# A change to a kernel

A Trainium2 kernel in raw Bass. Each change is traced through the code before it is run; then its result is given, and at the end why.

## The inputs

From the reference program:

~~~python
kernel_name = 'mk_gnn_resnorm_d4_gnn_r8_260f5a'
~~~

The reference program's inputs, by name, type and shape:

~~~text
x: float32 [1250, 512]
src: int32 [21250]
dst: int32 [21250]
edge_attr_4: float32 [21250, 4]
edge_attr_8: float32 [21250, 8]
L0_gnn_W_gat: float32 [512, 512]
L0_gnn_att_src: float32 [8, 64]
L0_gnn_att_dst: float32 [8, 64]
L0_gnn_gat_bias: float32 [512]
L0_gnn_bn_gamma: float32 [512]
L0_gnn_bn_beta: float32 [512]
L0_gnn_W_skip: float32 [512, 512]
L0_gnn_b_skip: float32 [512]
L1_gnn_W_up0: float32 [128, 128]
L1_gnn_W_up1: float32 [128, 128]
L1_gnn_W_mlp1: float32 [8, 64]
L1_gnn_W_mlp2: float32 [64, 64]
L1_gnn_W_mlp3: float32 [64, 64]
L1_gnn_W_mlp4: float32 [64, 512]
L1_gnn_W_out0: float32 [256, 128]
L1_gnn_W_out1: float32 [256, 128]
L2_gnn_W: float32 [512, 512]
L2_gnn_a: float32 [1024, 1]
L2_gnn_base_w: float32 [512, 512]
L2_gnn_spline_w: float32 [512, 512, 8]
L3_gnn_w: float32 [512, 1024]
~~~

## The kernel

This version passes the check below. Parts that the changes do not touch are left out, as marked.

~~~python
import numpy as np
import concourse.bass as bass
from concourse import mybir
from contextlib import ExitStack
N, D, E = 1250, 512, 21250
H, C = 8, 64
MUL, HID = 128, 64
NP, NB = 125, 10
KT = D // 128
EC = E // NP
GT = 4
GS = GT * 128
# ... lines 13 to 22 left out
NSPL = 8
STEP = 2.0 / 5
KAPPA = (1.0 / 6.0) ** (1.0 / 3.0)
# ... lines 26 to 32 left out
HALF = N // 2 + 1
HROWS = 4
SPAN = 2 * HALF
# ... lines 36 to 45 left out
HB = NB // 2
assert E + NDB * 127 <= NT * 128 and G % 4 == 0
assert NP * NB == N and NP * EC == E and ROUNDS * SB == EC and ROUNDS % 2 == 1
class Chain:
    def __init__(self, eng, sem):
        self.eng, self.sem, self.n, self.i, self.per, self.at = eng, sem, 0, None, 0, 0
    def link(self, ins):
        ins.then_inc(self.sem, 1)
        self.at += 1
        if self.i is None:
            self.n, self.at = self.n + self.at, 0
            self.eng.wait_ge(self.sem, self.n)
        else:
            self.eng.wait_ge(self.sem, self.i * self.per + (self.n + self.at))
# ... lines 60 to 63 left out
    def enter(self, i, per):
        self.i, self.per, self.at = i, per, 0
    def leave(self, times):
        assert self.at == self.per, (self.at, self.per)
        self.n += times * self.per
        self.i, self.at = None, 0
def build(nc, a, out):
# ... lines 71 to 73 left out
    bf16, f16, u16 = mybir.dt.bfloat16, mybir.dt.float16, mybir.dt.uint16
# ... lines 75 to 78 left out
    with ctx:
        def sb(name, shape, dt=f32):
            return ctx.enter_context(nc.sbuf_tensor(name, shape, dt))
# ... lines 82 to 86 left out
        as_rows = dram("as_rows", (2 * H, N))
        uv_rows = dram("uv_rows", (2 * H, N))
        den_rows = dram("den_rows", (H, N))
        rec_rows = dram("rec_rows", (H, N))
# ... lines 91 to 97 stand in the diff
        gcol = sb("gcol", [NDB, 1])
        w64 = sb("w64", [NDB, 4])
        ind = sb("ind", [NDB, G // 2, TP])
        sel_r = sb("sel_r", [128, 2 * H])
# ... lines 102 to 105 left out
        ident = sb("ident", [128, 128])
# ... lines 107 to 113 left out
        mv = sb("mv", [NP, NB, 2])
        bst = sb("bst", [NP, NB, 6])
        rstd = sb("rstd", [NP, NB])
# ... lines 117 to 119 left out
        def at(off, shape, dt=f32):
            size = int(np.prod(shape[1:]))
            words = size if dt in (f32, f32r, i32, u32) else (size + 1) // 2
            assert off + words <= ARENA
            v = arena[:shape[0], off:off + words]
            if dt != f32:
                v = v.bitcast(dt)
            if len(shape) == 3:
                v = v.rearrange("p (a b) -> p a b", a=shape[1])
            if len(shape) == 4:
                v = v.rearrange("p (a b c) -> p a b c", a=shape[1], b=shape[2])
            return v
        PS = ctx.enter_context(nc.psum_tensor("PS", [128, 8, 512], f32))
# ... lines 133 to 211 left out
        ring = at(10240, [128, 2 * GT, D])
        xT1 = at(14336, [128, KT, N])
        xup_st = at(19500, [NP, 2, D])
# ... lines 215 to 229 left out
        w_l2, w2T = at(26976, [128, KT, D]), at(20600, [128, KT, D])
        expw = sb("expw", [1, 1])
        a2r, a2 = sb("a2r", [2 * KT, 128]), sb("a2", [128, 2, KT])
        xT2 = at(20480, [128, KT, N])
# ... lines 234 to 253 stand in the diff
        s_asb_free = sem("s_asb_free")
        s_asb_in0 = sem("s_asb_in0")
        s_asb_in1 = sem("s_asb_in1")
        s_basis_ok = sem("s_basis_ok")
# ... lines 258 to 271 left out
        s_cslot_ok = sem("s_cslot_ok")
# ... lines 273 to 300 left out
        s_l2_cp = sem("s_l2_cp")
        s_ln_sd = sem("s_ln_sd")
# ... lines 303 to 324 left out
        s_psum_ok = sem("s_psum_ok")
# ... lines 326 to 333 left out
        s_sa_ok = sem("s_sa_ok")
# ... lines 335 to 339 left out
        s_silu_ok = sem("s_silu_ok")
# ... lines 341 to 346 left out
        s_sp_free = sem("s_sp_free")
        s_sq2_ok = sem("s_sq2_ok")
        s_st_ok = sem("s_st_ok")
        s_st_ps = sem("s_st_ps")
        s_sv_ok = sem("s_sv_ok")
# ... lines 352 to 370 left out
        s_wl2_in = sem("s_wl2_in")
        s_wl3_in = sem("s_wl3_in")
        s_small_in = sem("s_small_in")
        s_r4_cp = sem("s_r4_cp")
        s_wsp_in0 = sem("s_wsp_in0")
        s_wsp_in1 = sem("s_wsp_in1")
        s_x_in = sem("s_x_in")
        s_x_in1 = sem("s_x_in1")
        s_x_ok = sem("s_x_ok")
# ... lines 380 to 383 left out
        s_xt3_cp = sem("s_xt3_cp")
        s_xt3_ps = sem("s_xt3_ps")
# ... lines 386 to 393 left out
        s_y2_cp = sem("s_y2_cp")
        s_y3_cp = sem("s_y3_cp")
        s_y3_ps = sem("s_y3_ps")
        s_z_cp = sem("s_z_cp")
        s_z_ps = sem("s_z_ps")
# ... lines 399 to 427 left out
        mm_no = {key: k + 1 for k, key in enumerate(products_in_order())}
        silu_no = {key: k + 1 for k, key in enumerate(silus_in_order())}
        def hid2(n):
# ... lines 431 to 436 stand in the diff
        def _(sp):
            sp.dma_start(dsti, a["dst"].rearrange("(p e) -> p e", p=NP)).then_inc(s_dst_in, 16)
            sp.dma_start(srci, a["src"].rearrange("(p e) -> p e", p=NP)).then_inc(s_rec_in, 16)
            sp.dma_start(a4, a["edge_attr_4"].rearrange("(p e) k -> p e k", p=NP)).then_inc(s_rec_in, 16)
            sp.dma_start(a8, a["edge_attr_8"].rearrange("(p e) k -> p e k", p=NP)).then_inc(s_rec_in, 16)
            sp.dma_start(x_sb[:, HB:, :], a["x"].rearrange("(b p) n -> p b n", p=NP)[:, HB:, :]).then_inc(s_x_in1, 16)
# ... lines 443 to 452 left out
            sp.dma_start(w_skip, kview(a["L0_gnn_W_skip"])).then_inc(s_small_in, 16)
# ... lines 454 to 466 left out
            def load_row(h):
                if h >= HROWS + 2:
                    sp.wait_ge(s_asb_free, h + 1)
                sp.dma_start(as_b[:, h % 2, :], as_rows[h:h + 1, :].to_broadcast([NP, N])).then_inc(s_asb_in0 if h % 2 == 0 else s_asb_in1, 16)
# ... lines 471 to 485 left out
            for q in range(2):
                sp.dma_start(UV[:, 1, q, :], uv_rows[1 + q * H:2 + q * H, :].to_broadcast([NP, N])).then_inc(s_uv_in1, 16)
# ... lines 488 to 498 left out
            sp.dma_start(w_o0, kview(a["L1_gnn_W_out0"])).then_inc(s_w1_in, 16)
            sp.dma_start(w_o1, kview(a["L1_gnn_W_out1"])).then_inc(s_w1_in, 16)
            sp.dma_start(w_l2, kview(a["L2_gnn_W"])).then_inc(s_wl2_in, 16)
            sp.dma_start(a2r[:], a["L2_gnn_a"].rearrange("(r p) k -> r (p k)", p=128)).then_inc(s_wl2_in, 16)
# ... lines 503 to 505 left out
            def load_h3(pair, par):
                sp.dma_start(h3[:, par, :], h3_rows[bass.ds(pair, 1), :, :].rearrange("q p n -> (q p) n"))\
                  .then_inc(s_h3_in0 if par == 0 else s_h3_in1, 16)
            def load_recs(pair, par):
                sp.dma_start(gld[:, par, :], recs.rearrange("(p i t) k -> i p (t k)", i=NDG, t=TP)
                             [bass.ds(pair, 1), :, :].rearrange("i p k -> (i p) k"))\
# ... lines 512 to 515 left out
            with sp.Fori(0, G // 4 - 1) as i:
                for par in range(2):
                    sp.wait_ge(s_gidx_ok, i * 2 + (par + 1))
                    load_recs(i * 2 + (par + 2), par)
                    sp.wait_ge(s_tpw_ps, i * (2 * TP) + TP * (par + 1))
# ... lines 521 to 539 stand in the diff
            sp.wait_ge(s_out_done, 16 * NB)
        @block.gpsimd
        def _(pool):
            pool.memset(upper[:], 1.0)
            pool.memset(ident[:], 0.0)
# ... lines 545 to 562 left out
            pool.iota(cen[:], pattern=[[1, NSPL]], base=0, channel_multiplier=0, allow_small_or_imprecise_dtypes=True)
# ... lines 564 to 579 left out
            with pool.Fori(0, H // 2 - 1) as i:
                pool.wait_ge(s_head_free, i * 2 + 4)
                pool.nop(nofuse=True)
                for q in range(2):
                    pool.dma_start(den_rows[bass.ds(i * 2 + q, 1), :], drow[q * C:q * C + 1, :]).then_inc(s_den_io, 16)
                pool.wait_ge(s_den_io, i * 96 + 32)
                pool.nop(nofuse=True)
                pool.dma_start(dcol[:], den_rows[bass.ds(i * 2, 2), :].rearrange("h (p j) -> p h j", p=NP)).then_inc(s_den_io, 16)
                pool.wait_ge(s_rrow_ok, i + 1)
                pool.nop(nofuse=True)
                pool.dma_start(rec_rows[bass.ds(i * 2, 2), :].rearrange("h (p j) -> p h j", p=NP), rcol[:]).then_inc(s_den_io, 16)
# ... lines 591 to 593 left out
                for q in range(2):
                    pool.dma_start(rrow[q * C:(q + 1) * C, :], rec_rows[bass.ds(i * 2 + q, 1), :].to_broadcast([C, N]))\
# ... lines 596 to 600 left out
            with pool.Fori(0, G // 4) as i:
                for par in range(2):
# ... lines 603 to 611 left out
                    for m in range(TP):
                        if m % 2 == 0:
                            pool.wait_ge(s_prod_ok, i * (2 * TP) + (TP * par + m + 2))
                            pool.nop(nofuse=True)
# ... lines 616 to 622 stand in the diff
        def _(pe):
            t = nc.tensor
            def transposes(src, ready, done, copied, banks, copied0=0):
                for b in range(NB):
# ... lines 627 to 630 left out
                    for k in range(KT):
                        ins = t.transpose(PS[:, banks[b % 2], k * 128:k * 128 + NP], src(b, k), ident[:NP, :NP])
                    ins.then_inc(done, 1)
            def node_product(lhs, rhs, nk, done, copied, banks, cols=D):
                for b in range(NB):
                    if b >= 2:
                        pe.wait_ge(copied, b - 1)
                    for k in range(nk):
                        ins = t.matmul(PS[:NP, banks[b % 2], 0:cols], lhs(b, k), rhs(k), start=(k == 0), stop=(k == nk - 1))
                    ins.then_inc(done, 1)
            def blk_of(v):
                return lambda b, k: v[:, k, b * NP:(b + 1) * NP]
            def uv_transposes(src, nr, done, b0):
                for b in range(NB):
                    ins = t.transpose(PS[:nr, b0 + b // 4, (b % 4) * NP:(b % 4 + 1) * NP], src[:, b, 0:nr], ident[:NP, :NP])
                ins.then_inc(done, 1)
# ... lines 647 to 671 left out
            def node_block(b, w, done, copied):
# ... lines 673 to 676 left out
                ins.then_inc(done, 1)
            def quad_rows(w, xt, q, bank, done):
# ... lines 679 to 682 left out
                ins.then_inc(done, 1)
# ... lines 684 to 883 left out
            def x1_transposes(b):
                pe.wait_ge(s_x_ok, b + 1)
# ... lines 886 to 908 left out
            for b in range(NB + 3):
                if b == 5:
                    pe.wait_ge(s_wl2_in, 32)
                    t.transpose(PS[:, 1, 0:2 * KT], a2r[:], ident[:2 * KT, :2 * KT]).then_inc(s_wt_ps, 1)
# ... lines 913 to 965 left out
            def x2_transposes(b):
                pe.wait_ge(s_x_ok, NB + b + 1)
# ... lines 968 to 1016 left out
            def agg_part(w, b0, k):
                for q in range(3):
                    n0, n1 = q * 512, min(N, (q + 1) * 512)
                    ins = t.matmul(PS[:, b0 + q, 0:n1 - n0], w, P50[:, k, n0:n1], start=(k == 0), stop=(k == NB - 1))
                return ins
            def x_feat(k, f):
                return x_sb[:, k, f * 128:(f + 1) * 128]
# ... lines 1024 to 1029 left out
            def all_parts(f, b0):
                for k in range(NB):
                    ins = agg_part(x_feat(k, f), b0, k)
                ins.then_inc(s_l2_agg, 1)
            pe.wait_ge(s_l2_cp, 1)
            pe.wait_ge(s_psum_ok, NB - 1)
            for q in range(3):
                n0, n1 = q * 512, min(N, (q + 1) * 512)
                ins = t.matmul(PS[:, q, 0:n1 - n0], ones[:NP, 0:128], Psum[:, n0:n1], start=True, stop=True)
            ins.then_inc(s_l2_agg, 1)
            pe.wait_ge(s_l2_cp, 2)
# ... lines 1041 to 1093 stand in the diff
                    ins = t.matmul(PS[:NP, b % 2, :], cnt50[:, k, b * NP:(b + 1) * NP], z_sb[:, k, :],
                                   start=(k == 0), stop=(k == NB - 1))
                ins.then_inc(s_y3_ps, 1)
        @block.scalar
        def _(act):
            A = nc.scalar.activation
            act.dma_start(x_sb[:, 0:HB, :], a["x"].rearrange("(b p) n -> p b n", p=NP)[:, 0:HB, :]).then_inc(s_x_in, 16)
            act.dma_start(w_gat, kview(a["L0_gnn_W_gat"])).then_inc(s_w0_in, 16)
            def ln_sqrt(layer, b):
                act.wait_ge(s_ln_var, (layer - 1) * NB + b + 1)
                A(rstd[:, b:b + 1], mv[:, b, 1:2], ACT.Sqrt, bias=epsc[:NP, :]).then_inc(s_ln_sd, 1)
            def evac_T(dst, done, copied, banks, layer=0, then=None):
                if layer:
                    ln_sqrt(layer, 0)
                for b in range(NB):
                    if layer and b + 1 < NB:
                        ln_sqrt(layer, b + 1)
                    act.wait_ge(done, b + 1)
                    A(dst[:, :, b * NP:(b + 1) * NP],
                      PS[:, banks[b % 2], :].rearrange("p (k n) -> p k n", k=KT)[:, :, 0:NP], ACT.Copy).then_inc(copied, 1)
                    if then and b >= 1:
                        then(b - 1)
                if then:
                    then(NB - 1)
            def evac_uv(dst, nr, b0, ok, done):
                act.wait_ge(done, 1)
# ... lines 1120 to 1131 left out
            def gat_out(b):
                act.wait_ge(s_h_ps, b + 1)
                A(h_sb[:, b, :], PS[:NP, 6 + b % 2, :], ACT.Copy).then_inc(s_h_cp, 1)
            def w_transposed(c):
                act.wait_ge(s_wt_ps, c + 1)
                A(wgT[:, c, :], PS[:, 2 + c % 2, :], ACT.Copy).then_inc(s_wa_cp, 1)
            for b in range(NB):
                act.wait_ge(s_xt_ps, b + 1)
                A(xT[:, :, b * NP:(b + 1) * NP],
                  PS[:, 4 + b % 2, :].rearrange("p (k n) -> p k n", k=KT)[:, :, 0:NP], ACT.Copy).then_inc(s_xt_cp, 1)
# ... lines 1142 to 1147 left out
            A(wa[:, :, 0:2 * H], PS[:, 2, 0:KT * 2 * H].rearrange("p (k n) -> p k n", k=KT), ACT.Copy).then_inc(s_wa_cp, 1)
            for b in range(HB, NB - 2):
                gat_out(b)
            def quad_out(q, bank):
                n0, n1 = q * 512, min(N, (q + 1) * 512)
                act.wait_ge(s_r4_ps, q + 1)
                A(rows4[:, n0:n1], PS[:NP, bank, 0:n1 - n0], ACT.Copy).then_inc(s_r4_cp, 1)
            def rows_out(q):
                n0, n1 = q * 512, min(N, (q + 1) * 512)
                act.wait_ge(s_rows_ps, q + 1)
                A(rows16[:, n0:n1], PS[:2 * H, 2 + q % 2, 0:n1 - n0], ACT.Copy).then_inc(s_rows_cp, 1)
# ... lines 1159 to 1172 left out
            def counts_out(n):
# ... lines 1174 to 1177 left out
                A(cnt_ev[:, n % 3, :], psv, ACT.Copy).then_inc(s_cnt_left, 1)
            def skip_out(b):
                act.wait_ge(s_skip_ps, b + 1)
                A(x_sb[:, b, :], PS[:NP, 6 + b % 2, :], ACT.Copy).then_inc(s_skip_cp, 1)
            for n in range(NPAIR):
                counts_out(n)
                if n == 1:
                    act.wait_ge(s_cols_ps, 1)
                    A(sc[:].rearrange("p b n -> p (b n)"), PS[:NP, 6, 0:NB * 2 * H], ACT.Copy).then_inc(s_cols_cp, 1)
# ... lines 1187 to 1189 left out
            for b in range(NB):
                for q in range(3):
                    u, j0, j1 = 3 * b + q, 4 * q, min(NB, 4 * q + 4)
                    act.wait_ge(s_cntt_ps, u + 1)
                    A(cnt_s[:, j0:j1, b * NP:(b + 1) * NP],
                      PS[:NP, 6 + u % 2, 0:(j1 - j0) * NP].rearrange("p (j n) -> p j n", n=NP), ACT.Copy).then_inc(s_cnts_cp, 1)
# ... lines 1196 to 1202 left out
            def feat_in(blk):
# ... lines 1204 to 1207 left out
                A(fT[:, blk % 2, 0:w], PS[:, 0, 0:w], ACT.Copy).then_inc(s_ft_cp, 1)
            def silu1(n):
                w = width(n // 4) * 128
                act.wait_ge(s_mlp_ps, max(mm_no[1, n], mm_no[2, n - 4] if n >= 4 else 0))
                A(hid1[:, n % 4, 0:w], PS[:, n % 4, 0:w], ACT.Silu, scale=sc0).then_inc(s_hid_ok, 1)
            def silu2(n):
                w = width(n // 4) * 128
                act.wait_ge(s_mlp_ps, max(mm_no[2, n], mm_no[3, n - 4] if n >= 4 else 0))
                A(hid2(n)[:, 0:w], PS[:, 4 + n % 2, 0:w], ACT.Silu, scale=sc1).then_inc(s_hid_ok, 1)
            def silu3(n):
# ... lines 1218 to 1221 left out
                A(hid3[:, n % 4, 0:w], PS[:, 6 + n % 2, 0:w], ACT.Silu, scale=sc1).then_inc(s_hid_ok, 1)
# ... lines 1223 to 1240 left out
            def rows_in(dst, n):
                for q in range(2):
                    for c in range(3):
                        n0, n1 = c * 4 * NP, min(N, (c + 1) * 4 * NP)
                        act.wait_ge(s_uvt2_ps, n + 3 * q + c + 1)
                        A(dst[:, q, n0:n1], PS[:NP, 3 * q + c, 0:n1 - n0], ACT.Copy).then_inc(s_uv2_in, 1)
# ... lines 1247 to 1253 left out
            act.sem_inc(s_mlp_done, 2)
# ... lines 1255 to 1298 left out
            def xup_out(b):
# ... lines 1300 to 1302 left out
                A(xup_st[:, b % 2, :], PS[:NP, 2 + b % 2, :], ACT.Copy, scale=float(MUL) ** -0.5).then_inc(s_xup_cp, 1)
                if b == 3:
                    act.wait_ge(s_wt_ps, KT + 2)
                    A(a2[:].rearrange("p q t -> p (q t)"), PS[:, 1, 0:2 * KT], ACT.Copy).then_inc(s_wa_cp, 1)
                if 4 <= b < 4 + KT:
                    act.wait_ge(s_wt_ps, KT + (b - 4) + 3)
                    A(w2T[:, b - 4, :], PS[:, b % 2, :], ACT.Copy).then_inc(s_wa_cp, 1)
            evac_T(xT1, s_xt1_ps, s_xt1_cp, (4, 5), 1, xup_out)
            act.wait_ge(s_wt_ps, 2 * KT + 3)
            A(wa2[:, :, 0:2], PS[:, 5, 0:KT * 2].rearrange("p (k n) -> p k n", k=KT), ACT.Copy).then_inc(s_wa_cp, 1)
            act.wait_ge(s_w1_in, 16 * 6)
            A(w_o0[:, 1, :], w_o0[:, 1, :], ACT.Copy, scale=3.0 ** -0.5).then_inc(s_wo_ok, 1)
# ... lines 1315 to 1327 left out
            def x2_in(b):
                act.wait_ge(s_xt2_ps, b + 1)
                A(xT2[:, :, b * NP:(b + 1) * NP],
                  PS[:, 6 + b % 2, :].rearrange("p (k n) -> p k n", k=KT)[:, :, 0:NP], ACT.Copy).then_inc(s_xt2_cp, 1)
            m5 = msgT.rearrange("p (h j) (b n) -> p h j b n", h=2, n=DB)
            def msg_in(b):
                for h in range(2):
                    act.wait_ge(s_mt_ps, 2 * b + h + 1)
                    A(m5[:, h, :, 4 * b:4 * b + 4, :].rearrange("p j b n -> p b j n"),
                      PS[:, 2 * (b % 2) + h, :].rearrange("p (b j n) -> p b j n", b=4, n=DB), ACT.Copy).then_inc(s_mt_cp, 1)
            for b in range(NB):
                msg_in(b)
                if b >= 1:
                    ln_sqrt(2, b - 1)
                if b >= 3:
                    x2_in(b - 3)
            ln_sqrt(2, NB - 1)
            for b in range(NB - 3, NB):
                x2_in(b)
            for q in range(3):
                n0, n1 = q * 512, min(N, (q + 1) * 512)
                act.wait_ge(s_r4_ps, 4 + q)
                A(rows4b[:, n0:n1], PS[:, q, 0:n1 - n0], ACT.Copy).then_inc(s_r4_cp, 1)
            for q in range(3):
                n0, n1 = q * 512, min(N, (q + 1) * 512)
                act.wait_ge(s_st_ps, q + 1)
                A(st_b[:, n0:n1], PS[:NP, 3 + q, 0:n1 - n0], ACT.Copy).then_inc(s_st_ok, 1)
            act.wait_ge(s_cols2_ps, 1)
            A(sc[:, :, 0:2], PS[:NP, 6, 0:NB * 2].rearrange("p (b n) -> p b n", n=2), ACT.Copy).then_inc(s_cols2_cp, 1)
            rows_in(UV2, 6)
            for k in range(NB):
                act.wait_ge(s_t2_ok, k + 1)
# ... lines 1360 to 1376 stand in the diff
                        A(as3(sv), av, ACT.Abs, scale=KAPPA / STEP, bias=cslot[:, par:par + 1]).then_inc(s_sv_ok, 1)
                        act.wait_ge(s_sa_ok, i * 4 + (16 * half + 2 * par + 1))
                        A(sa2, sa, ACT.Square).then_inc(s_sq2_ok, 1)
                        act.wait_ge(s_sa_ok, i * 4 + (16 * half + 2 * par + 2))
# ... lines 1381 to 1388 stand in the diff
        def _(dve):
            v = nc.vector
            ch = Chain(dve, s_dve_chain)
            link = ch.link
# ... lines 1393 to 1406 left out
            v.tensor_tensor(tot_e[:, 1:NDB], cum_e[:, 1:NDB, EC - 1], cum_e[:, 0:NDB - 1, EC - 1], ALU.subtract).then_inc(s_tot_ok, 1)
# ... lines 1408 to 1458 left out
            v.tensor_tensor(tot[:, 1:NBK], cum_k[:, 1:NBK, EC - 1], cum_k[:, 0:NBK - 1, EC - 1], ALU.subtract).then_inc(s_tot_ok, 1)
# ... lines 1460 to 1485 left out
            for j in range(ROUNDS):
# ... lines 1487 to 1497 left out
                v.tensor_tensor(lane_src[:, rs], lane_oh[:, rs], of_pairs(src_f, 128), ALU.mult).then_inc(s_sort_ok, 1)
# ... lines 1499 to 1523 left out
            def dst_onehots(w):
                if w >= 2:
                    dve.wait_ge(s_cnt_ps, WP * (w - 1))
                v.tensor_tensor(oh_dst[:, w % 2 * WP:(w % 2 + 1) * WP],
                                iota2[:, 0:2 * NP].rearrange("p (c t) -> p c t", t=2).unsqueeze(1).to_broadcast([128, WP, NP, 2]),
                                srt_d[:, 2 * WP * w:2 * WP * (w + 1)].rearrange("p (a t) -> p a t", t=2).unsqueeze(2)
                                .to_broadcast([128, WP, NP, 2]), ALU.is_equal).then_inc(s_oha_ok, 1)
# ... lines 1531 to 1574 left out
            for h in range(H):
# ... lines 1576 to 1588 left out
                if h == 1:
                    dve.wait_ge(s_cnts_cp, 3 * NB)
                    dve.sem_inc(s_max_stage, 1)
# ... lines 1592 to 1604 left out
            dve.sem_inc(s_uv_ok, 1)
            dve.sem_inc(s_uv_free, 2)
            dve.sem_inc(s_head_free, 2)
            dve.sem_inc(s_norm_ok, 1)
            dve.sem_inc(s_pv_done, WR)
            dve.wait_ge(s_uv2_in, 6)
            dve.wait_ge(s_mlp_done, 1)
            dve.sem_inc(s_uv_in0, 32)
            def t_tile(dst, U, V, cc, ok):
                v.scalar_tensor_tensor(dst, U, cc, V, ALU.add, ALU.max).then_inc(ok, 1)
            def p_tile(dst, e, cm, ok):
                v.scalar_tensor_tensor(dst, e, 1.0, cm, ALU.min, ALU.mult).then_inc(ok, 1)
# ... lines 1617 to 1623 left out
            def recip_columns(i):
                dve.wait_ge(s_den_io, i * 96 + 48)
                v.reciprocal(rcol[:], dcol[:]).then_inc(s_rrow_ok, 1)
            def recip_rows(i):
                dve.wait_ge(s_head_free, i * 2 + 4)
                v.reciprocal(rrow, rrow).then_inc(s_rrow_ok, 1)
                dve.wait_ge(s_rrow_ok, H // 2)
            def normalise(i):
                o_i = OT[:, bass.ds(i, 1), :].rearrange("p a n -> p (a n)")
                v.tensor_tensor(o_i, o_i, rrow, ALU.mult).then_inc(s_norm_ok, 1)
            def dve_head(h, i, par, last=False, rec=None):
                for sblk in range(NB):
# ... lines 1636 to 1641 left out
                    if sblk + LEAD == NB:
                        dve.wait_ge(s_t_ok, h * NB + NB)
                        dve.sem_inc(s_uv_free, 1)
# ... lines 1645 to 1683 left out
            def ln_stats(b):
                link(v.bn_stats(bst[:, b, :], x_sb[:, b, :]))
                v.bn_aggr(mv[:, b, :], bst[:, b, :]).then_inc(s_ln_var, 1)
            def layernorm(layer, add, had=0):
                n0 = (layer - 1) * NB
                for b in range(NB + 1):
                    if had <= b < NB:
                        add(b)
                        ln_stats(b)
                    if b >= 1:
                        dve.wait_ge(s_ln_sd, n0 + b)
                        link(v.reciprocal(rstd[:, b - 1:b], rstd[:, b - 1:b]))
                        v.tensor_scalar(x_sb[:, b - 1, :], x_sb[:, b - 1, :], mv[:, b - 1, 0:1], rstd[:, b - 1:b],
                                        ALU.subtract, ALU.mult).then_inc(s_x_ok, 1)
                dve.wait_ge(s_x_ok, n0 + NB)
            def add1(b):
                dve.wait_ge(s_o_ps, b + 1)
                v.tensor_tensor(x_sb[:, b, :], x_sb[:, b, :], PS[:NP, 6 + b % 2, :], ALU.add).then_inc(s_o_cp, 1)
# ... lines 1702 to 1705 left out
            dve.sem_inc(s_prod_ok, TP)
            dve.sem_inc(s_scat_done, 4)
            dve.sem_inc(s_sel_ok, 2 * TP)
            dve.sem_inc(s_gsum_ok, 4)
            def products(m, par, n, n_pair, n_gath):
# ... lines 1711 to 1713 left out
                if m % 4 == 0:
                    dve.wait_ge(s_sel_ok, n + (2 * TP - 4))
                    dl = gslot[:, par, :].rearrange("p (t k) -> p t k", k=RW)[:, m:m + 4, R_DL:R_DL + 1]
                    v.tensor_tensor(eq4[:, m // 4, :].rearrange("p (t n) -> p t n", t=4),
                                    iota_dst[:, 0:DB].unsqueeze(1).to_broadcast([128, 4, DB]),
                                    dl.to_broadcast([128, 4, DB]), ALU.is_equal).then_inc(s_eq_ok, 1)
# ... lines 1720 to 1725 left out
                v.tensor_tensor(pr[:, :, 1:4, :], w[:, 1:4:2, :].unsqueeze(2).to_broadcast([128, 2, 3, MUL]),
                                xg[:, 1:4, :].unsqueeze(1).to_broadcast([128, 2, 3, MUL]), ALU.mult).then_inc(s_prod_ok, 1)
# ... lines 1728 to 1750 left out
            two_groups(G // 4 - 1, 1, last=True)
            dve.wait_ge(s_gsum_ok, NT + 4)
            dve.sem_inc(s_acc_done, 1)
            oscale = SILU2 * HID ** -0.5 * (2 * MUL) ** -0.5 / 10.0
            def add2(b):
                dve.wait_ge(s_y1_ps, b + 1)
                v.scalar_tensor_tensor(x_sb[:, b, 0:MUL], PS[:NP, 4 + b % 2, 0:MUL], oscale, x_sb[:, b, 0:MUL], ALU.mult, ALU.add)
                xv = x_sb[:, b, MUL:D].rearrange("p (u m) -> p m u", m=3)
                v.scalar_tensor_tensor(xv, PS[:NP, 4 + b % 2, MUL:D].rearrange("p (m u) -> p m u", m=3), oscale, xv,
                                       ALU.mult, ALU.add).then_inc(s_y1_cp, 1)
                dve.wait_ge(s_y1_cp, b + 1)
            layernorm(2, add2)
            link(v.tensor_scalar(nomask2, cnt_s[:], 0.0, NEG, ALU.is_equal, ALU.mult))
            dve.wait_ge(s_st_ok, 3)
            for b in range(NB):
                (link if b in (0, NB - 1) else ch.trail)(
                     v.tensor_tensor_reduce(out=junk2[:, b % 2, :], in0=nomask2[:, b, :], in1=st_b, scale=1.0, scalar=NEG,
                                            op0=ALU.add, op1=ALU.max, accum_out=mx1[:, b:b + 1]))
            link(v.scalar_tensor_tensor(mx1[:], mx1[:], 0.5 * NEG, mx1[:], ALU.is_gt, ALU.mult))
            dve.wait_ge(s_cols2_cp, 1)
            softmax_terms(1, sc[:, :, 0:1], sc[:, :, 1:2].rearrange("p b h -> p h b"), mx1[:].unsqueeze(2), True)
# ... lines 1772 to 1778 stand in the diff
                if j >= 2:
                    dve.wait_ge(s_psum_ok, j - 1)
                v.tensor_tensor(Psum, P50[:, 0, :] if j == 1 else Psum, P50[:, j, :], ALU.add).then_inc(s_psum_ok, 1)
# ... lines 1782 to 1791 left out
            link(v.tensor_scalar(cen[:], cen[:], -KAPPA, KAPPA * (1.0 + 1.0 / STEP), ALU.mult, ALU.add))
            dve.wait_ge(s_l2_agg, 3)
            ins = v.tensor_scalar(rden2, PS[:, 0:3, :].rearrange("p a n -> p (a n)")[:, 0:N], 0.5, None, ALU.max)
# ... lines 1795 to 1834 stand in the diff
                dve.wait_ge(s_y3_ps, b + 1)
                v.tensor_scalar(fin[:, b % 2, :], PS[:NP, b % 2, :], deg[:, b:b + 1], None, ALU.mult).then_inc(s_fin_ok, 1)
                dve.wait_ge(s_fin_ok, 2 * b + 1)
                v.tensor_tensor(fin[:, b % 2, :], fin[:, b % 2, :], PS[:NP, 4 + b % 2, :], ALU.add).then_inc(s_fin_ok, 1)
                dve.wait_ge(s_fin_ok, 2 * b + 2)
                v.scalar_tensor_tensor(x_sb[:, b, :], fin[:, b % 2, :], 0.0, x_sb[:, b, :], ALU.max, ALU.add).then_inc(s_y3_cp, 1)
                dve.wait_ge(s_y3_cp, b + 1)
            layernorm(4, add4)
# ... lines 1843 to 1846 left out
def kernel(**inputs):
# ... lines 1848 to 1856 left out
    laid["base_wT"] = _np.asarray(inputs["L2_gnn_base_w"]).T
# ... lines 1858 to 1868 left out
~~~

## The check

Each version is built for the chip and then run in the instruction-level simulator with its race detector on. The run must end, and the outputs must be finite and agree with the reference within bounds. A version can fail by a data race, a semaphore race, a deadlock, NaN or inf, wrong values, a read of memory that it has not written, or a refusal by the build. The simulator fills memory that was never written with NaN and refuses most reads of bytes that still belong to an earlier tile.

## Change 1, to the kernel above

~~~diff
--- before.py
+++ after.py
@@ -91,7 +91,9 @@
         h3_rows = dram("h3_rows", (G // 2, 128, GS))
         xup = dram("xup", (N, D))
         x_sb = sb("x_sb", [NP, NB, D])
-        cnt_d = sb("cnt_d", [NP, NB * SPAN], u16)
+        cnt_all = sb("cnt_d", [128, NB * SPAN], u16)
+        cnt_d = cnt_all[:NP, :]
+        base_w = cnt_all[:, 0:2 * KT * D].bitcast(f32)
         cnt_s = sb("cnt_s", [NP, NB, N], u16)
         gld = sb("gld", [128, 2, TP * RW])
         gpk = sb("gpk", [1, 2, G // 2], i32)
@@ -234,20 +236,20 @@
         st_b = at(10800, [NP, N])
         nomask2 = at(12100, [NP, NB, N], bf16)
         junk2 = at(18800, [NP, 2, N], bf16)
-        aggr = at(16600, [128, KT, N])
+        aggT = at(16600, [128, KT, N])
         rden2 = at(21700, [128, N])
         Psum = at(25500, [NP, N])
-        aggT = at(0, [128, KT, N])
-        basis = at(5000, [128, 2, KT * HB * NP])
         w_sp = at(12500, [128, 2, KT * D])
-        sv, sa, sbb, sa2, sb2 = (at(o, [128, KT * HB * NP]) for o in (10000, 16600, 19100, 21600, 24100))
+        basis_at = [at(o, [128, KT * HB * NP]) for o in (27000, 5000)]
+        silu_at = (basis_at[0], at(7500, [128, KT * HB * NP]))
+        sv, sa, sbb, sa2, sb2 = (at(o, [128, KT * HB * NP]) for o in (10000, 0, 2500, 21600, 24100))
         cen = sb("cen", [128, NSPL])
         cslot = sb("cslot", [128, 2])
-        w_l3 = at(0, [128, 2 * KT, D])
+        w_near, w_self = at(16600, [128, KT, D]), at(0, [128, KT, D])
         cnt50 = at(4100, [NP, NB, N])
-        z_sb = at(16700, [NP, NB, D])
-        fin = at(21900, [NP, 2, D])
-        xT3 = at(23200, [128, KT, N])
+        z_sb = at(18700, [NP, NB, D])
+        fin = at(2100, [NP, 2, D])
+        xT3 = at(24000, [128, KT, N])
         s_acc_done = sem("s_acc_done")
         s_acc_zero = sem("s_acc_zero")
         s_aggT_ok = sem("s_aggT_ok")
@@ -431,6 +433,8 @@
             return hid2_of[n // 2 % 2][:, n % 2, :]
         def kview(w):
             return w.rearrange("(k p) n -> p k n", p=128)
+        def y2_bank(half, b):
+            return (b + 3 + 5 * half) % 8
         def bass_row(v, p):
             return v.rearrange("(a n) -> a n", a=1).to_broadcast([p, v.shape[0]])
         @block.sync
@@ -521,19 +525,28 @@
                     load_h3(i * 2 + (par + 2), par)
             sp.wait_ge(s_p2_ok, NB)
             spl = a["spline_wT"].rearrange("q (k p) n -> q p k n", p=128)
-            for half in range(2):
-                sp.wait_ge(s_sp_free, 10 * half + 1)
-                sp.dma_start(w_sp[:, 0, :].rearrange("p (k n) -> p k n", k=KT), kview(a["base_wT"])).then_inc(s_wsp_in0, 16)
-                with sp.Fori(0, NSPL // 2) as i:
-                    for par in range(2):
-                        slot = 1 - par
-                        sp.wait_ge(s_sp_free, i * 2 + (9 * half + par + 2))
-                        sp.dma_start(w_sp[:, slot, :].rearrange("p (k n) -> p k n", k=KT),
-                                     spl[bass.ds(i * 2 + par, 1), :, :, :].rearrange("q p k n -> (q p) k n"))\
-                          .then_inc(s_wsp_in0 if slot == 0 else s_wsp_in1, 16)
-            sp.wait_ge(s_silu_ok, 2)
+            def spline_weights(q, slot):
+                sp.dma_start(w_sp[:, slot, :].rearrange("p (k n) -> p k n", k=KT),
+                             spl[bass.ds(q, 1), :, :, :].rearrange("q p k n -> (q p) k n"))\
+                  .then_inc(s_wsp_in0 if slot == 0 else s_wsp_in1, 16)
+            spline_weights(0, 1)
+            sp.wait_ge(s_psum_ok, NB)
+            sp.dma_start(base_w.rearrange("p (k n) -> p k n", k=KT), kview(a["base_wT"])).then_inc(s_wl2_in, 16)
+            spline_weights(1, 0)
+            with sp.Fori(0, NSPL // 2 - 1) as i:
+                for par in range(2):
+                    sp.wait_ge(s_sp_free, i * 2 + (par + 3))
+                    spline_weights(i * 2 + (par + 2), 1 - par)
+            with sp.Fori(0, NSPL // 2) as i:
+                for par in range(2):
+                    sp.wait_ge(s_sp_free, i * 2 + (NSPL + par + 1))
+                    spline_weights(i * 2 + par, 1 - par)
+            wl3 = a["w_l3T"].rearrange("(q k p) n -> q p k n", p=128, q=2)
+            sp.wait_ge(s_silu_ok, 3)
             sp.wait_ge(s_sv_ok, 2 * NSPL)
-            sp.dma_start(w_l3, kview(a["w_l3T"])).then_inc(s_wl3_in, 16)
+            sp.dma_start(w_near, wl3[1]).then_inc(s_wl3_in, 16)
+            sp.wait_ge(s_basis_ok, 2 * NSPL)
+            sp.dma_start(w_self, wl3[0]).then_inc(s_wl3_in, 16)
             for b in range(NB):
                 sp.wait_ge(s_x_ok, 3 * NB + b + 1)
                 sp.dma_start(out[b * NP:(b + 1) * NP, :], x_sb[:, b, :]).then_inc(s_out_done, 16)
@@ -616,7 +629,7 @@
                         pool.indirect_dma_start(out=ring[:, m, :], out_offset=None, in_=xup,
                                                 in_offset=bass.IndirectOffsetOnAxis(gidx[:, par, m:m + 1], 0))\
                             .then_inc(s_gath[m], 16)
-            pool.wait_ge(s_sp_free, 2 + 2 * (NSPL + 1))
+            pool.wait_ge(s_sp_free, 2 + 2 * NSPL)
             for k in range(NB):
                 pool.tensor_copy(cnt50[:, k, :], cnt_s[:, k, :]).then_inc(s_p3_ok, 1)
         @block.tensor
@@ -1041,53 +1054,67 @@
             all_parts(2, 3)
             pe.wait_ge(s_psum_ok, NB)
             all_parts(3, 0)
-            def spline_step(slot, first, last):
+            def spline_product(half, b, k, lhs, w, first):
+                return t.matmul(PS[:NP, y2_bank(half, b), :], lhs[:, (k * HB + b) * NP:(k * HB + b + 1) * NP],
+                                w[:, k * D:(k + 1) * D], start=(first and k == 0), stop=False, skip_group_check=True)
+            def spline_step(half, i, par):
+                slot = 1 - par
+                pe.wait_ge(s_wsp_in0 if slot == 0 else s_wsp_in1, i * 16 + 16 * (4 * half + 1))
+                pe.wait_ge(s_basis_ok, i * 2 + (NSPL * half + par + 1))
                 for b in range(HB):
                     for k in range(KT):
-                        ins = t.matmul(PS[:NP, b, :], basis[:, slot, (k * HB + b) * NP:(k * HB + b + 1) * NP],
-                                       w_sp[:, slot, k * D:(k + 1) * D], start=(first and k == 0), stop=(last and k == KT - 1),
-                                       skip_group_check=True)
+                        ins = spline_product(half, b, k, basis_at[slot], w_sp[:, slot, :], False)
                 ins.then_inc(s_sp_free, 1)
-            for half in range(2):
-                if half:
-                    pe.wait_ge(s_y2_cp, HB)
-                pe.wait_ge(s_wsp_in0, 16 * (5 * half + 1))
-                pe.wait_ge(s_silu_ok, half + 1)
-                spline_step(0, True, False)
-                with pe.Fori(0, NSPL // 2) as i:
-                    for par in range(2):
-                        slot = 1 - par
-                        if slot == 0:
-                            pe.wait_ge(s_wsp_in0, i * 16 + 16 * (5 * half + 2))
-                        else:
-                            pe.wait_ge(s_wsp_in1, i * 16 + 16 * (4 * half + 1))
-                        pe.wait_ge(s_basis_ok, i * 2 + (8 * half + par + 1))
-                        spline_step(slot, False, False)
-            for b in range(NB + 1):
-                if b < NB:
-                    pe.wait_ge(s_x_ok, 2 * NB + b + 1)
-                    if b >= 1:
-                        pe.wait_ge(s_xt3_cp, b)
-                    for k in range(KT):
-                        ins = t.transpose(PS[:, 7, k * 128:k * 128 + NP], x_sb[:, b, k * 128:(k + 1) * 128], ident[:NP, :NP])
-                    ins.then_inc(s_xt3_ps, 1)
-                if b >= 1:
-                    c = b - 1
-                    pe.wait_ge(s_xt3_cp, c + 1)
-                    if c == 0:
-                        pe.wait_ge(s_wl3_in, 16)
-                    if c >= 2:
-                        pe.wait_ge(s_z_cp, c - 1)
-                    for k in range(KT):
-                        ins = t.matmul(PS[:NP, 5 + c % 2, :], xT3[:, k, c * NP:(c + 1) * NP], w_l3[:, KT + k, :],
-                                       start=(k == 0), stop=(k == KT - 1))
-                    ins.then_inc(s_z_ps, 1)
+            pe.wait_ge(s_wl2_in, 48)
+            pe.wait_ge(s_silu_ok, 1)
+            for k in range(KT):
+                if k == KT - 1:
+                    pe.wait_ge(s_silu_ok, 2)
+                for b in range(HB):
+                    ins = spline_product(0, b, k, silu_at[0], base_w, True)
+            ins.then_inc(s_sp_free, 1)
+            with pe.Fori(0, NSPL // 2) as i:
+                for par in range(2):
+                    spline_step(0, i, par)
+            pe.wait_ge(s_silu_ok, 3)
+            for b in range(HB):
+                if b == 3:
+                    pe.wait_ge(s_y2_cp, 2)
+                for k in range(KT):
+                    spline_product(1, b, k, silu_at[1], base_w, True)
+            with pe.Fori(0, NSPL // 2) as i:
+                for par in range(2):
+                    spline_step(1, i, par)
+            def x3_transposes(b):
+                pe.wait_ge(s_x_ok, 2 * NB + b + 1)
+                if b >= 2:
+                    pe.wait_ge(s_xt3_cp, b - 1)
+                for k in range(KT):
+                    ins = t.transpose(PS[:, 7 - b % 2, k * 128:k * 128 + NP], x_sb[:, b, k * 128:(k + 1) * 128], ident[:NP, :NP])
+                ins.then_inc(s_xt3_ps, 1)
+            x3_transposes(0)
+            x3_transposes(1)
+            for c in range(NB):
+                pe.wait_ge(s_xt3_cp, c + 1)
+                if c == 0:
+                    pe.wait_ge(s_wl3_in, 16)
+                if c == 1:
+                    pe.wait_ge(s_y2_cp, HB + 1)
+                if c >= 2:
+                    pe.wait_ge(s_z_cp, c - 1)
+                for k in range(KT):
+                    ins = t.matmul(PS[:NP, 5 * (1 - c % 2), :], xT3[:, k, c * NP:(c + 1) * NP], w_near[:, k, :],
+                                   start=(k == 0), stop=(k == KT - 1))
+                ins.then_inc(s_z_ps, 1)
+                if c + 2 < NB:
+                    x3_transposes(c + 2)
             pe.wait_ge(s_z_cp, NB)
+            pe.wait_ge(s_wl3_in, 32)
             for b in range(NB):
                 if b >= 2:
                     pe.wait_ge(s_y3_cp, b - 1)
                 for k in range(KT):
-                    t.matmul(PS[:NP, 4 + b % 2, :], xT3[:, k, b * NP:(b + 1) * NP], w_l3[:, k, :], start=(k == 0), stop=(k == KT - 1))
+                    t.matmul(PS[:NP, 4 + b % 2, :], xT3[:, k, b * NP:(b + 1) * NP], w_self[:, k, :], start=(k == 0), stop=(k == KT - 1))
                 for k in range(NB):
                     if b == 0:
                         pe.wait_ge(s_p3_ok, k + 1)
@@ -1360,17 +1387,22 @@
                 if k >= 2:
                     act.wait_ge(s_p2_ok, k - 1)
                 A(e2[:, k % 2, :], t2[:, k % 2, :], ACT.Exp, bias=c2[:, 0, k:k + 1]).then_inc(s_e2_ok, 1)
-            for b0, f, done in ((0, 0, 1), (3, 1, 2), (3, 2, 4), (0, 3, 5)):
+            for b0, f, done in ((0, 0, 1), (3, 1, 2), (3, 2, 4)):
                 act.wait_ge(s_l2_agg, done)
-                A(aggr[:, f, :], PS[:, b0:b0 + 3, :].rearrange("p a n -> p (a n)")[:, 0:N], ACT.Copy).then_inc(s_l2_cp, 1)
+                A(aggT[:, f, :], PS[:, b0:b0 + 3, :].rearrange("p a n -> p (a n)")[:, 0:N], ACT.Copy).then_inc(s_l2_cp, 1)
             HW = HB * NP
+            def as3(v):
+                return v.rearrange("p (k n) -> p k n", k=KT)
             for half in range(2):
                 av = aggT[:, :, half * HW:(half + 1) * HW]
-                def as3(v):
-                    return v.rearrange("p (k n) -> p k n", k=KT)
-                act.wait_ge(s_aggT_ok, half + 1)
-                act.wait_ge(s_sp_free, 10 * half + 1)
-                A(as3(basis[:, 0, :]), av, ACT.Silu).then_inc(s_silu_ok, 1)
+                if half == 0:
+                    act.wait_ge(s_aggT_ok, KT - 1)
+                    A(as3(silu_at[0])[:, 0:KT - 1, :], av[:, 0:KT - 1, :], ACT.Silu).then_inc(s_silu_ok, 1)
+                    act.wait_ge(s_aggT_ok, KT)
+                    A(as3(silu_at[0])[:, KT - 1, :], av[:, KT - 1, :], ACT.Silu).then_inc(s_silu_ok, 1)
+                else:
+                    act.wait_ge(s_aggT_ok, KT + 1)
+                    A(as3(silu_at[1]), av, ACT.Silu).then_inc(s_silu_ok, 1)
                 with act.Fori(0, NSPL // 2) as i:
                     for par in range(2):
                         act.wait_ge(s_cslot_ok, i * 2 + (8 * half + par + 1))
@@ -1381,8 +1413,20 @@
                         A(sb2, sbb, ACT.Square).then_inc(s_sq2_ok, 1)
             def z_out(b):
                 act.wait_ge(s_z_ps, b + 1)
-                A(z_sb[:, b, :], PS[:NP, 5 + b % 2, :], ACT.Copy).then_inc(s_z_cp, 1)
-            evac_T(xT3, s_xt3_ps, s_xt3_cp, (7, 7), 3, z_out)
+                A(z_sb[:, b, :], PS[:NP, 5 * (1 - b % 2), :], ACT.Copy).then_inc(s_z_cp, 1)
+            def x3_in(b):
+                act.wait_ge(s_xt3_ps, b + 1)
+                A(xT3[:, :, b * NP:(b + 1) * NP],
+                  PS[:, 7 - b % 2, :].rearrange("p (k n) -> p k n", k=KT)[:, :, 0:NP], ACT.Copy).then_inc(s_xt3_cp, 1)
+            for b in range(HB):
+                ln_sqrt(3, b)
+            for b in range(NB):
+                x3_in(b)
+                if b < HB:
+                    ln_sqrt(3, HB + b)
+                if b >= 1:
+                    z_out(b - 1)
+            z_out(NB - 1)
             for b in range(NB):
                 ln_sqrt(4, b)
         @block.vector
@@ -1772,7 +1816,7 @@
             v.tensor_copy(c8[:, 0, :], sc8[:, 0, :])
             link(v.tensor_copy(c2[:, 0, :], sc2[:, 0, :]))
             dve.sem_inc(s_uv2_ok, 1)
-            dve.sem_inc(s_sp_free, 2)
+            dve.sem_inc(s_sp_free, 1)
             dve.wait_ge(s_uv2_in, 12)
             def add_tile(j):
                 dve.wait_ge(s_p2_ok, j + 1)
@@ -1795,40 +1839,61 @@
             ins.then_inc(s_psum_ok, 1)
             dve.wait_ge(s_psum_ok, NB)
             link(v.reciprocal(rden2, rden2))
+            for f in range(KT - 1):
+                dve.wait_ge(s_l2_cp, f + 1)
+                v.tensor_tensor(aggT[:, f, :], aggT[:, f, :], rden2, ALU.mult).then_inc(s_aggT_ok, 1)
             dve.wait_ge(s_l2_agg, 5)
-            dve.wait_ge(s_l2_cp, KT)
             for half in range(2):
                 cols = slice(half * HB * NP, (half + 1) * HB * NP)
-                v.tensor_tensor(aggT[:, :, cols], aggr[:, :, cols],
-                                rden2[:, cols].unsqueeze(1).to_broadcast([128, KT, HB * NP]), ALU.mult).then_inc(s_aggT_ok, 1)
-            dve.wait_ge(s_aggT_ok, 2)
-            for half in range(2):
-                with dve.Fori(0, NSPL // 2) as i:
-                    ch.enter(i, 4)
-                    for par in range(2):
-                        slot = 1 - par
-                        v.tensor_copy(cslot[:, par:par + 1], cen[:, bass.ds(i * 2 + par, 1)]).then_inc(s_cslot_ok, 1)
-                        dve.wait_ge(s_sv_ok, i * 2 + (8 * half + par + 1))
-                        v.tensor_scalar(sa, sv, 2 * KAPPA, 2 * KAPPA, ALU.min, ALU.subtract).then_inc(s_sa_ok, 1)
-                        v.tensor_scalar(sbb, sv, KAPPA, KAPPA, ALU.min, ALU.subtract).then_inc(s_sa_ok, 1)
-                        dve.wait_ge(s_sq2_ok, i * 4 + (16 * half + 2 * par + 1))
-                        link(v.tensor_tensor(sa2, sa2, sa, ALU.mult))
-                        dve.wait_ge(s_sq2_ok, i * 4 + (16 * half + 2 * par + 2))
-                        link(v.tensor_tensor(sb2, sb2, sbb, ALU.mult))
-                        dve.wait_ge(s_sp_free, i * 2 + (9 * half + par + 2))
-                        v.scalar_tensor_tensor(basis[:, slot, :], sb2, 4.0, sa2, ALU.mult, ALU.subtract).then_inc(s_basis_ok, 1)
-                ch.leave(NSPL // 2)
-                dve.wait_ge(s_sp_free, 9 * half + 11)
-                if half == 0:
-                    for b in range(HB):
-                        v.tensor_tensor(x_sb[:, b, :], x_sb[:, b, :], PS[:NP, b, :], ALU.add).then_inc(s_y2_cp, 1)
-                    dve.wait_ge(s_y2_cp, HB)
-                    for b in range(HB):
-                        ln_stats(b)
+                v.tensor_tensor(aggT[:, KT - 1, cols], PS[:, 0:3, :].rearrange("p a n -> p (a n)")[:, cols],
+                                rden2[:, cols], ALU.mult).then_inc(s_aggT_ok, 1)
+            dve.wait_ge(s_aggT_ok, KT + 1)
+            def basis_step(half, i, par):
+                slot = 1 - par
+                v.tensor_copy(cslot[:, par:par + 1], cen[:, bass.ds(i * 2 + par, 1)]).then_inc(s_cslot_ok, 1)
+                dve.wait_ge(s_sv_ok, i * 2 + (8 * half + par + 1))
+                v.tensor_scalar(sa, sv, 2 * KAPPA, 2 * KAPPA, ALU.min, ALU.subtract).then_inc(s_sa_ok, 1)
+                v.tensor_scalar(sbb, sv, KAPPA, KAPPA, ALU.min, ALU.subtract).then_inc(s_sa_ok, 1)
+                dve.wait_ge(s_sq2_ok, i * 4 + (16 * half + 2 * par + 1))
+                link(v.tensor_tensor(sa2, sa2, sa, ALU.mult))
+                dve.wait_ge(s_sq2_ok, i * 4 + (16 * half + 2 * par + 2))
+                link(v.tensor_tensor(sb2, sb2, sbb, ALU.mult))
+                dve.wait_ge(s_sp_free, i * 2 + (8 * half + par + 1))
+                v.scalar_tensor_tensor(basis_at[slot], sb2, 4.0, sa2, ALU.mult, ALU.subtract).then_inc(s_basis_ok, 1)
             def add3(b):
-                v.tensor_tensor(x_sb[:, b, :], x_sb[:, b, :], PS[:NP, b - HB, :], ALU.add).then_inc(s_y2_cp, 1)
-                dve.wait_ge(s_y2_cp, b + 1)
-            layernorm(3, add3, had=HB)
+                v.tensor_tensor(x_sb[:, b, :], x_sb[:, b, :], PS[:NP, y2_bank(b // HB, b % HB), :], ALU.add).then_inc(s_y2_cp, 1)
+            def scale3(b):
+                dve.wait_ge(s_ln_sd, 2 * NB + b + 1)
+                link(v.reciprocal(rstd[:, b:b + 1], rstd[:, b:b + 1]))
+                v.tensor_scalar(x_sb[:, b, :], x_sb[:, b, :], mv[:, b, 0:1], rstd[:, b:b + 1],
+                                ALU.subtract, ALU.mult).then_inc(s_x_ok, 1)
+            with dve.Fori(0, NSPL // 2) as i:
+                ch.enter(i, 4)
+                for par in range(2):
+                    basis_step(0, i, par)
+            ch.leave(NSPL // 2)
+            for i in range(NSPL // 2):
+                for par in range(2):
+                    basis_step(1, i, par)
+                    if i == 0 and par == 0:
+                        dve.wait_ge(s_sp_free, NSPL + 2)
+                        for b in range(HB):
+                            add3(b)
+            dve.wait_ge(s_y2_cp, HB)
+            for b in range(HB + 1):
+                if b < HB:
+                    ln_stats(b)
+                if b >= 1:
+                    scale3(b - 1)
+            dve.wait_ge(s_sp_free, 2 * NSPL + 2)
+            for b in range(HB, NB + 1):
+                if b < NB:
+                    add3(b)
+                    dve.wait_ge(s_y2_cp, b + 1)
+                    ln_stats(b)
+                if b > HB:
+                    scale3(b - 1)
+            dve.wait_ge(s_x_ok, 3 * NB)
             link(v.tensor_scalar(deg[:], deg[:], 1.0, None, ALU.max))
             link(v.reciprocal(deg[:], deg[:]))
             def add4(b):
~~~

### Trace

**1. Hunks.**
- Buffers: `cnt_d` becomes a 125-row view of `cnt_all`; `base_w` is its first 4096 u16 columns read as 2048 f32.
- Arena: `aggr` becomes `aggT` at 16600. `basis_at`, `silu_at`, `sa`, `sbb`, `w_near`, `w_self`, `z_sb`, `fin` and `xT3` are new or moved.
- `y2_bank`: half 0 uses banks 3..7, half 1 uses banks 0..4.
- SP: `spline_weights`, `base_w` on `s_wl2_in`, two loads on `s_wl3_in`.
- Pool: `s_sp_free` 18.
- PE: silu products, spline steps, transposes in banks 7/6, z in banks 5/0.
- ACT: three evacuations, split Silu, `x3_in`, new sqrt order.
- DVE: one `s_sp_free` increment, in-place scaling, `basis_step`, `add3`, `scale3`.

**2. Space.** A 4×5×125 tile is 2500 words. The ranges are:
- `sa` 0–2500, `sbb` 2500–5000
- `basis_at[1]` 5000–7500, `silu_at[1]` 7500–10000, `sv` 10000–12500
- `w_sp` 12500–16596, `aggT` 16600–21600
- `sa2` 21600–24100, `sb2` 24100–26600
- `basis_at[0]` and `silu_at[0]` 27000–29500
- later: `w_self` 0–2048, `fin` 2100–3124, `cnt50` 4100–16600, `w_near` 16600–18648, `z_sb` 18700–23820, `xT3` 24000–29000

No two tiles live together overlap. `ARENA` and the place of `P50` are not printed.

**3. Is `base_w` written before it is read, on all 128 rows?** SP loads it after `s_psum_ok` reaches `NB`, and PE waits `s_wl2_in` 48. The two earlier printed loads give 32, and the earlier PE wait of 32 precedes the DVE work behind `s_psum_ok`. The late count needs all three loads. The last readers of `cnt_d` are not printed.

**4. In-place `aggT`.** ACT copies f = 0, 1, 2, giving `s_l2_cp` 1, 2, 3; DVE waits `f + 1` for each. Feature 3 comes from banks 0..2 after `s_l2_agg` 5, in two halves. `s_aggT_ok` runs 3, 4, 5. ACT waits 3, then 4, then 5 for half 1, which matches. The multiply has one PSUM and one SBUF input, which is legal.

Can half 0's product hit a bank still being read? Banks 3..5 were read by the f = 2 copy, and `s_silu_ok` 1 follows `s_aggT_ok` 3, which follows that copy. The printed readers of banks 6 and 7 on ACT precede the Silu in program order.

**5. `s_sp_free` by hand.** DVE gives 1, the half 0 silu product makes 2, and steps 0..7 make 3..10. The half 1 silu product gives none, and its steps make 11..18.
- `basis_step(0,0,0)` waits 1 and writes slot 1. `(0,0,1)` waits 2 and writes slot 0, which is `silu_at[0]`, now consumed.
- `(0,1,0)` waits 3, so step 0 is done. `(1,0,0)` waits 9, so step 6, the last reader of slot 1, is done. `(1,3,1)` waits 16, so half 1's step 5 is done.
- Half 0's adds wait 10 and half 1's wait 18. Pool waits 18. All agree.

**6. Spline weights.** Tables 0 and 1 go to slots 1 and 0. The first loop's waits run 3, 4, …, 8 for tables 2..7. The second loop's run 9..16 for tables 0..7. PE waits 16·(4·half + i + 1) on the slot's own semaphore: first 16, middle 80 at half 1, last 128. A slot is refilled only after its step, and that step waited the previous load. One load per semaphore is in flight at a time.

**7. PSUM between halves.** Half 1's blocks 3 and 4 use banks 3 and 4; PE waits `s_y2_cp` 2, the reads of `add3(0)` and `add3(1)`, which are those banks. DVE then reads banks 5..7 while PE writes 0..4. Start flags are set once per bank, at k = 0, so no later step clears a partial sum. Could DVE and PE block each other? DVE issues `basis_step(1,0,0)` before its adds, then meets 10 from half 0 alone, so PE's `s_y2_cp` wait is served.

**8. Third layer norm.** ACT does five sqrts, then `x3_in(0)`, sqrt 5, `x3_in(1)`, sqrt 6, `z_out(0)`. DVE's `scale3(5)` needs sqrt 5, which needs only the first transpose. That transpose needs `s_x_ok` 21 and PE's finished half 1. PE's transpose 5 comes at c = 3, after four first-half blocks that are already scaled. Block 9's sqrt follows `x3_in(4)`. No cycle appears.

Banks: transposes alternate 7 and 6 with `s_xt3_cp` b − 1. z at c = 0 uses bank 5, whose add is done. z at c = 1 uses bank 0 after `s_y2_cp` 6, which covers `add3(5)`. Final products use banks 4, 5, 0 and 1 after `s_z_cp` 10 and all adds.

**9. DVE chain.** `ch.enter(i, 4)` and two links for each of two steps give 4; `leave(4)` agrees. The second half links outside a loop. `add3` results are read by `ln_stats` after a `s_y2_cp` wait, and the statistics by `bn_aggr` after a link.

**10. Late weights: is the region free?** `w_near` waits `s_silu_ok` 3 and `s_sv_ok` 16, so every ACT read of `aggT` is over. `w_self` waits `s_basis_ok` 16, so `sa` is dead. `cnt50` starts after 18, when `sv`, `sbb`, `basis_at[1]` and `w_sp` are dead.

**11. Late weights: which load meets the wait?** SP issues

`sp.dma_start(w_near, wl3[1]).then_inc(s_wl3_in, 16)`
`sp.wait_ge(s_basis_ok, 2 * NSPL)`
`sp.dma_start(w_self, wl3[0]).then_inc(s_wl3_in, 16)`

and PE at c = 0 does `pe.wait_ge(s_wl3_in, 16)` before reading `w_near`. Does anything put the first load's completion before the second's issue? The wait between them is on `s_basis_ok`, raised by DVE. Its chain runs through `sv`, squares and weights in `w_sp`; none of it waits on `s_wl3_in`. Nor does PE's wait hold the second load back, since no printed SP wait before it follows that PE point.

So both loads may be in flight, each giving up to 16 separate +1s. The Trainium skill's DMA page says two DMAs in flight on one semaphore can let a wait for the first pass early, because the later one's engine completions fill the count. It also says completion is not FIFO per issuing engine. A value of 16 can therefore mix both loads. The last basis step takes several microseconds of DVE and ACT work, so the first load usually lands; that is timing, not order. The second wait, 32, is the full total and is sound. Some other printed streams split by parity (`s_wsp_in0`/`s_wsp_in1`, `s_h3_in0`/`s_h3_in1`) or wait the full sum (`s_w1_in` 96).

**12. Weighing.** Banks, slots, counts and lifetimes close. One fault remains: the wait at 16 on `s_wl3_in` can be met by increments of either weight load. Values would probably still be right under simulator timing, so the race detector should meet it first, as a semaphore race. The main doubt is whether the detector treats two loads of one queue as ordered. The forecast is a semaphore race on `s_wl3_in`.

Verdict before the run: it fails with a semaphore race (chance of passing: 35 in 100).

### Result

The version failed with a semaphore race.

~~~text
SemaphoreRace: PE (I-4224) waits for semaphore $221 s_wl3_in >= 16, which can be met by SP (I-348) (incremented it to 16) and also by SP (I-350) (incremented it to 32): on hardware the wait may pass after either.
~~~

## Why change 1 failed

Another version passed the same check. Against the failing version:

~~~diff
--- before.py
+++ after.py
@@ -546,7 +546,7 @@
             sp.wait_ge(s_sv_ok, 2 * NSPL)
             sp.dma_start(w_near, wl3[1]).then_inc(s_wl3_in, 16)
             sp.wait_ge(s_basis_ok, 2 * NSPL)
-            sp.dma_start(w_self, wl3[0]).then_inc(s_wl3_in, 16)
+            sp.dma_start(w_self, wl3[0]).then_inc(s_wl2_in, 16)
             for b in range(NB):
                 sp.wait_ge(s_x_ok, 3 * NB + b + 1)
                 sp.dma_start(out[b * NP:(b + 1) * NP, :], x_sb[:, b, :]).then_inc(s_out_done, 16)
@@ -1109,7 +1109,7 @@
                 if c + 2 < NB:
                     x3_transposes(c + 2)
             pe.wait_ge(s_z_cp, NB)
-            pe.wait_ge(s_wl3_in, 32)
+            pe.wait_ge(s_wl2_in, 64)
             for b in range(NB):
                 if b >= 2:
                     pe.wait_ge(s_y3_cp, b - 1)
~~~

Two SP loads increment one semaphore: `w_near` and then `w_self`, each `.then_inc(s_wl3_in, 16)`. PE, at `c == 0`, waits `s_wl3_in` for 16 before it reads `w_near`. SP waits for `s_basis_ok` between the loads, but that count comes from DVE's spline steps. Nothing on that path observes the first load's completion, and PE's wait does not hold back the second issue. DVE passes all its basis steps before `scale3(0)`, which the first transpose needs, so `w_self` may already be issued when PE reaches the wait. The message names both increments, to 16 and to 32.

Before the change a single `w_l3` load raised `s_wl3_in`, so 16 had one meaning.

The repair sends `w_self` to `s_wl2_in` and has PE wait there for 64. This is a cure: `s_wl3_in` again has one load. On `s_wl2_in`, `w_self` is issued after `s_basis_ok` 16, which needs `s_sp_free` 16, hence after PE passed its wait for 48.

The deciding rule comes from the message and the Trainium skill's DMA page: two DMAs in flight on one semaphore can jointly fill a wait. A chip could thus let PE read unlanded `w_near` rows; this was not run.

The trace in hindsight. The forecast was right. Step 11 decided it: it found the two loads, the wait for 16 and the missing order, and reached the real cause. Step 12's doubt, whether two loads of one queue count as ordered, is settled: their completion increments do not.

Step 8 is false in "sqrt 5, which needs only the first transpose": `ln_sqrt(3, 5)` also waits `s_ln_var` for 26. DVE raises that in `ln_stats(5)` before `scale3(5)`, so its finding of no cycle stands.

Steps 2 and 3 rested on left-out lines: `ARENA`, the place of `P50` and the last readers of `cnt_d`. The passing version keeps those lines, and the simulator accepted it. Step 11's "usually lands" is a guess about timing.

To carry over. When one load is split into two on the same semaphore and a consumer waits for the first alone, not for the full total, check that the second cannot be issued until the first has completed or the consumer's wait for the first has passed; a wait on an unrelated semaphore between the issues does not do that.
